# A change to a kernel

A Trainium2 kernel in raw Bass. Each change is traced through the code before it is run; then its result is given, and at the end why.

## The reference

~~~python
import numpy as np
import jax
import jax.numpy as jnp
def _softmax(x, axis=-1):
    return jax.nn.softmax(x, axis=axis)
def _gelu(x):
    return jax.nn.gelu(x, approximate=True)
def _silu(x):
    return jax.nn.silu(x)
def _sigmoid(x):
    return jax.nn.sigmoid(x)
def _layernorm(x, axis=-1, eps=1e-05):
    m = jnp.mean(x, axis=axis, keepdims=True)
    v = jnp.var(x, axis=axis, keepdims=True)
    return (x - m) / jnp.sqrt(v + eps)
def _scatter_add(tgt, idx, src, axis=0):
    return tgt.at[idx].add(src)
def _segment_sum(src, seg, n):
    return jax.ops.segment_sum(src, seg, n)
kernel_name = 'mk_adj_preln_d1_adj_r2_415518'
def setup_inputs(seed: int=0):
    np.random.seed(seed)
    _w = jnp.asarray
    def _rec_inputs():
        import jax
        import jax.numpy as jnp
        _gk = jax.random.key(seed)
        x = -0.0005207 + 1.001 * jax.random.normal(jax.random.fold_in(_gk, 1), (8192, 256), jnp.float32)
        _a = jax.random.bernoulli(jax.random.fold_in(_gk, 2), 0.000976562, (8192, 8192))
        _a = jnp.logical_or(_a, jnp.eye(8192, dtype=bool))
        _af = _a.astype(jnp.float32)
        _af = _af * jax.random.uniform(jax.random.fold_in(_gk, 3), (8192, 8192), jnp.float32, 0.05, 1)
        adj = _af
        return (x, adj)
    x, adj = _rec_inputs()
    def _L0_gnn_setup():
        import jax, jax.numpy as jnp
        import numpy as np
        N = 2048
        IN_F = 256
        OUT_F = 256
        key = jax.random.key(seed)
        k1, k2, k3, k4 = jax.random.split(key, 4)
        x = jax.random.normal(k1, (N, IN_F), dtype=jnp.float32)
        adj = jax.random.uniform(k2, (N, N), dtype=jnp.float32)
        bound = 1.0 / np.sqrt(IN_F)
        W = jax.random.uniform(k3, (OUT_F, IN_F), minval=-bound, maxval=bound, dtype=jnp.float32)
        b = jax.random.uniform(k4, (OUT_F,), minval=-bound, maxval=bound, dtype=jnp.float32)
        return {'x': x, 'adj': adj, 'W': W, 'b': b}
    _L0_gnn_all = _L0_gnn_setup()
    _L0_gnn_in = {k: v for k, v in _L0_gnn_all.items() if k in ('W', 'b')}
    del _L0_gnn_all
    return {'x': x, 'adj': adj, 'L0_gnn_W': _L0_gnn_in['W'], 'L0_gnn_b': _L0_gnn_in['b']}
def reference(x, adj, L0_gnn_W, L0_gnn_b):
    import jax
    import jax.numpy as jnp
    def _L0_gnn_ref(x, adj, W, b):
        import jax, jax.numpy as jnp
        import numpy as np
        N = 2048
        IN_F = 256
        OUT_F = 256
        adj_hat = adj + jnp.eye(adj.shape[0], dtype=adj.dtype)
        d = 1.0 / jnp.sqrt(adj_hat.sum(axis=1))
        norm_adj = d[:, None] * adj_hat * d[None, :]
        h = norm_adj @ x
        return h @ W.T + b
    h = jnp.maximum(_layernorm(x, axis=-1), 0.0)
    x = x + _L0_gnn_ref(h, adj, L0_gnn_W, L0_gnn_b)
    return x
_drawn_inputs = setup_inputs
def setup_inputs(seed=0):
    import zlib
    import numpy as np
    out = dict(_drawn_inputs(seed))
    spreads = {}
    factors = {}
    for name, (base, spread) in spreads.items():
        noise = np.random.default_rng([zlib.crc32(name.encode()), seed]).standard_normal(out[name].shape)
        drawn = base * np.exp(spread * noise) if base else spread * noise
        out[name] = jnp.asarray(drawn.astype(out[name].dtype))
    for name, factor in factors.items():
        out[name] = (out[name] * factor).astype(out[name].dtype)
    return out
~~~

## The kernel

This version passes the check below. Lines that stand in the diff are not repeated here, as marked.

~~~python
from contextlib import ExitStack
import concourse.bass as bass
from concourse import mybir
P = 128
N = 8192
F = 256
R = 512
C = R // P
BLOCKS = N // R
GROUP = 4
GROUPS = BLOCKS // GROUP
BODY = 4
AHEAD = C * BODY
ROW_BODIES = BLOCKS // BODY
LN_EPS = 1e-5
GW = 2 * F + 2
SUMMED = F + 2
SUM4, MIX4, MUL4 = "NNNN", "TNTN", "TTTT"
PASS1_LOOPS = [[(SUM4, 2), (SUM4, 2)], [(MIX4, 2), (SUM4, 2)], [(MIX4, 2), (MIX4, 2)], [(MIX4, 2), (MUL4, 2)]]
class Phase:
    def __init__(self, second, group, loops, bodies_before, t_before, rows_before, acc_before):
        self.second, self.group, self.loops = second, group, loops
        self.row0 = GROUP * group
        self.bodies = sum(n for _, n in loops)
        self.t_units = sum(kind.count("T") * n for kind, n in loops)
        self.n_units = sum(kind.count("N") * n for kind, n in loops)
        self.t_first = GROUP * group if second else 0
# ... lines 28 to 44 stand in the diff
        bodies += GROUP * ph.bodies
        t += GROUP * ph.t_units
# ... lines 47 to 52 stand in the diff
    PHASES = phases()
    FIRST, SECOND = PHASES[:GROUPS], PHASES[GROUPS:]
    base_dram = nc.dram_tensor("base_dram", (BLOCKS, P, C, F), f32)
    ctx = ExitStack()
    with ctx:
        def sb(name, shape, dt=f32):
            return ctx.enter_context(nc.sbuf_tensor(name, shape, dt))
        def pb(name, shape):
            return ctx.enter_context(nc.psum_tensor(name, shape, f32))
        def sem(name):
            return ctx.enter_context(nc.semaphore(name))
        G = sb("G", [P, N // P, GW], f32r)
        raw = [sb(f"raw{s}", [P, C, R]) for s in range(BODY)]
        a_hi = sb("a_hi", [P, C, R], f32r)
        a_lo = sb("a_lo", [P, C, R], f32r)
        wt = sb("wt", [P, 2, F])
        bias_all = sb("bias_all", [P, F])
        ident = sb("ident", [P, P])
        zeros = sb("zeros", [P, P], f32r)
        minus_half = sb("minus_half", [P, C])
        x_in = sb("x_in", [P, C, F])
        x_bias = sb("x_bias", [P, C, F])
        h = sb("h", [P, C, F])
        h_t = sb("h_t", [P, 2, R])
        stats = sb("stats", [P, C, 6])
        meanvar = sb("meanvar", [P, C, 2])
        var_eps = sb("var_eps", [P, C])
        rstd = sb("rstd", [P, C])
# ... lines 81 to 96 stand in the diff
        tile_used = sem("tile_used")
        const_in = sem("const_in")
        ident0 = sem("ident0")
        const_ready = sem("const_ready")
        x_here = sem("x_here")
        x_free = sem("x_free")
        stats_ready = sem("stats_ready")
        pool_step = sem("pool_step")
        h_ready = sem("h_ready")
        tr_ready = sem("tr_ready")
        ht_ready = sem("ht_ready")
        g_ready = sem("g_ready")
        g_used = sem("g_used")
        act_sums = sem("act_sums")
# ... lines 111 to 117 stand in the diff
        base_here = sem("base_here")
        acc_free = sem("acc_free")
        scaled_ready = sem("scaled_ready")
        out_ready = sem("out_ready")
        out_stored = sem("out_stored")
        pool_gate = sem("pool_gate")
        dve_gate = sem("dve_gate")
        def gate(eng, signal):
            eng.sem_inc(signal, 1)
        block = ctx.enter_context(nc.Block())
        @block.sync
        def _(sp):
            sp.dma_start(wt[:, :, :], w_t).then_inc(const_in, 16)
            sp.dma_start(bias_all[:, :], bias[0:1, :].broadcast_to([P, F])).then_inc(const_in, 16)
            def load(ph, row, kind, body, t0, n0, i):
                t, n = t0 + i * kind.count("T"), n0 + i * kind.count("N")
                for s, what in enumerate(kind):
                    unit = BODY * body + s
# ... lines 136 to 156 stand in the diff
            pool.memset(minus_half[:, :], -0.5)
            pool.memset(zeros[:, :].bitcast(f32), 0.0)
            pool.memset(G[:, :, F:F + 2].bitcast(f32), 1.0)
            pool.wait_ge(ident0, 1)
            pool.affine_select(out=ident[:, :], in_=ident[:, :], compare_op=ALU.not_equal, fill=1.0, base=0,
# ... lines 162 to 213 stand in the diff
            def units(ph, row, kind, body, t0, n0, i):
                t = ph.t_before + ph.t_units * row + t0 + i * kind.count("T")
                n = n0 + i * kind.count("N")
                for s, what in enumerate(kind):
                    act.wait_ge(raw_in[s], 16 * (body + 1))
                    if what == "T":
                        for b in range(C):
                            act.wait_ge(tile_used, C * t + b + 1)
                            nc.scalar.copy(a_hi[:, b, :], raw[s][:, b, :]).then_inc(act_done, 1)
                        t = t + 1
                    else:
                        for c in range(C // 2):
# ... lines 226 to 264 stand in the diff
                    if what == "T":
                        for b in range(C):
                            dve.wait_ge(act_done, AHEAD + C * (BODY * body + s) + b + 1)
                            nc.vector.tensor_tensor(a_lo[:, b, :], raw[s][:, b, :], a_hi[:, b, :].bitcast(f32),
                                                    ALU.subtract).then_inc(dve_done, 1)
                    else:
                        dve.wait_ge(raw_in[s], 16 * (body + 1))
# ... lines 272 to 411 stand in the diff
    from concourse.bass_utils import run_bass_kernel_spmd
    x, adj = np.asarray(x), np.asarray(adj)
    W, b = np.asarray(L0_gnn_W), np.asarray(L0_gnn_b)
    x_rows = np.ascontiguousarray(x.reshape(BLOCKS, C, P, F).transpose(0, 2, 1, 3))
    adj_t = np.ascontiguousarray(adj.reshape(BLOCKS, R, BLOCKS, C, P).transpose(0, 2, 4, 3, 1))
    adj_n = np.ascontiguousarray(adj.reshape(BLOCKS, C, P, BLOCKS, R).transpose(0, 3, 2, 1, 4))
    w_t = np.ascontiguousarray(W.T.reshape(2, P, F).transpose(1, 0, 2))
    bias = np.ascontiguousarray(b.reshape(1, F))
    given = {"x_rows": x_rows, "adj_t": adj_t, "adj_n": adj_n, "w_t": w_t, "bias": bias}
    nc = bacc.Bacc("TRN2", target_bir_lowering=False, num_devices=1)
    args = [nc.dram_tensor(name, a.shape, mybir.dt.from_np(a.dtype), kind="ExternalInput").ap()
            for name, a in given.items()]
    out = nc.dram_tensor("out_rows", x_rows.shape, mybir.dt.float32, kind="ExternalOutput").ap()
    gnn_kernel(nc, *args, out)
    r = run_bass_kernel_spmd(nc, [given], core_ids=[0])
    got = r.results[0]["out_rows"]
    return np.ascontiguousarray(got.transpose(0, 2, 1, 3).reshape(N, F))
~~~

## The check

Each version is built for the chip and then run in the instruction-level simulator with its race detector on. The run must end, and the outputs must be finite and agree with the reference within bounds. A version can fail by a data race, a semaphore race, a deadlock, NaN or inf, wrong values, a read of memory that it has not written, or a refusal by the build. The simulator fills memory that was never written with NaN and refuses most reads of bytes that still belong to an earlier tile.

## Change 1, to the kernel above

~~~diff
--- before.py
+++ after.py
@@ -28,17 +28,17 @@
         self.n_first = GROUP * group
         self.bodies_before, self.t_before = bodies_before, t_before
         self.rows_before, self.acc_before = rows_before, acc_before
-    def parts(self):
-        body = t = n = 0
-        for kind, count in self.loops:
-            yield kind, count, body, t, n
-            body += count
-            t += count * kind.count("T")
-            n += count * kind.count("N")
+    def loop(self, k, row):
+        before = self.loops[:k]
+        return [(kind, count, self.bodies_before + self.bodies * row + sum(n for _, n in before),
+                 sum(n * what.count("T") for what, n in before), sum(n * what.count("N") for what, n in before))
+                for kind, count in self.loops[k:k + 1]]
+    def at(self, row):
+        return self.row0 + row
 def phases():
     found, bodies, t, rows, acc = [], 0, 0, 0, 0
     plans = [(False, g, PASS1_LOOPS[g]) for g in range(GROUPS)]
-    plans += [(True, g, [(MUL4, GROUPS - g)]) for g in range(GROUPS)]
+    plans += [(True, g, [(MUL4, 1), (MUL4, GROUPS - g - 1)][:GROUPS - g]) for g in range(GROUPS)]
     for second, g, loops in plans:
         ph = Phase(second, g, loops, bodies, t, rows, acc)
         found.append(ph)
@@ -47,6 +47,11 @@
         rows += GROUP
         acc += GROUP if ph.t_units else 0
     return found
+def each_row(eng, plan, step):
+    for ph, behind in zip(plan, [*plan[1:], None]):
+        with eng.Fori(0, GROUP - 1) as row:
+            step(ph, row, ph, row + 1)
+        step(ph, GROUP - 1, behind, 0)
 def gnn_kernel(nc, x_rows, adj_t, adj_n, w_t, bias, out_rows):
     f32, f32r = mybir.dt.float32, mybir.dt.float32r
     ALU, ACT, AX = mybir.AluOpType, mybir.ActivationFunctionType, mybir.AxisListType.X
@@ -81,16 +86,16 @@
         newton = sb("newton", [P, C])
         sums = sb("sums", [P, C, BLOCKS])
         total = sb("total", [P, C])
-        total2 = sb("total2", [P, C])
+        d_row = sb("d_row", [P, C])
         d_all = sb("d_all", [P, N // P])
         part = sb("part", [P, C, SUMMED])
         g_all = sb("g_all", [P, C, F])
         base_in = x_in
         scaled = h
         result = g_all
-        acc = pb("acc", [P, C, 512])
-        tr_ps = pb("tr_ps", [P, 2, 512])
-        g_ps = pb("g_ps", [P, 2, 512])
+        acc = pb("acc", [P, 2 * C, 512])
+        tr_ps = acc[:, C:C + 2, :]
+        g_ps = acc[:, C + 2:C + 4, :]
         raw_in = [sem(f"raw_in{s}") for s in range(BODY)]
         act_done = sem("act_done")
         dve_done = sem("dve_done")
@@ -111,7 +116,8 @@
         sums_free = sem("sums_free")
         total_ready = sem("total_ready")
         d_ready = sem("d_ready")
-        dve_step = sem("dve_step")
+        stats_step = sem("stats_step")
+        g_added = sem("g_added")
         G_ready = sem("G_ready")
         base_ready = sem("base_ready")
         base_stored = sem("base_stored")
@@ -136,21 +142,22 @@
                     sp.wait_ge(act_done, C * unit + C)
                     sp.wait_ge(dve_done, C * unit + C)
                     if what == "T":
-                        src = adj_t[bass.ds(ph.row0 + row, 1), bass.ds(ph.t_first + t, 1), :, :, :]
+                        src = adj_t[bass.ds(ph.at(row), 1), bass.ds(ph.t_first + t, 1), :, :, :]
                         t = t + 1
                     else:
-                        src = adj_n[bass.ds(ph.row0 + row, 1), bass.ds(ph.n_first + n, 1), :, :, :]
+                        src = adj_n[bass.ds(ph.at(row), 1), bass.ds(ph.n_first + n, 1), :, :, :]
                         n = n + 1
                     sp.dma_start(raw[s][:, :, :], src.rearrange("a b p c j -> (a b p) c j")).then_inc(raw_in[s], 16)
             for ph in PHASES:
                 with sp.Fori(0, GROUP) as row:
                     if not ph.second:
-                        sp.wait_ge(x_free, ph.rows_before + row + 1)
-                        sp.dma_start(x_in[:, :, :], x_rows[bass.ds(ph.row0 + row, 1), :, :, :].rearrange(
+                        sp.wait_ge(x_free, ph.at(row) + 1)
+                        sp.dma_start(x_in[:, :, :], x_rows[bass.ds(ph.at(row), 1), :, :, :].rearrange(
                             "a p c f -> (a p) c f")).then_inc(x_here, 16)
-                    for kind, count, body0, t0, n0 in ph.parts():
-                        with sp.Fori(0, count) as i:
-                            load(ph, row, kind, ph.bodies_before + ph.bodies * row + body0 + i, t0, n0, i)
+                    for k in range(2):
+                        for kind, count, body, t0, n0 in ph.loop(k, row):
+                            with sp.Fori(0, count) as i:
+                                load(ph, row, kind, body + i, t0, n0, i)
         @block.gpsimd
         def _(pool):
             pool.memset(ident[:, :], 0.0).then_inc(ident0, 1)
@@ -162,52 +169,65 @@
                                pattern=[[-1, P]], channel_multiplier=1).then_inc(const_ready, 1)
             pool.wait_ge(const_ready, 1)
             pool.wait_ge(const_in, 32)
-            STEPS = 10
+            NORM_STEPS, ROW_STEPS = 6, 10
             def rsqrt(step, out, v):
                 step(pool.tensor_tensor(out, v, minus_half[:, :], ALU.pow))
                 step(pool.tensor_tensor(newton[:, :], out, out, ALU.mult))
                 step(pool.tensor_tensor(newton[:, :], newton[:, :], v, ALU.mult))
                 step(pool.tensor_scalar(newton[:, :], newton[:, :], -0.5, 1.5, ALU.mult, ALU.add))
                 return pool.tensor_tensor(out, out, newton[:, :], ALU.mult)
-            for ph in FIRST:
-                with pool.Fori(0, GROUP) as row:
-                    done = [0]
-                    at = ph.rows_before + row
-                    def step(ins):
-                        done[0] += 1
-                        ins.then_inc(pool_step, 1)
-                        pool.wait_ge(pool_step, at * STEPS + done[0])
-                        gate(pool, pool_gate)
-                    pool.wait_ge(stats_ready, at + 1)
+            bias_c = bias_all[:, :].rearrange("p (a f) -> p a f", a=1).broadcast_to([P, C, F])
+            def normalise(at, step):
+                pool.wait_ge(stats_ready, at + 1)
+                gate(pool, pool_gate)
+                step(pool.tensor_scalar(var_eps[:, :], meanvar[:, :, 1], LN_EPS, None, ALU.add))
+                step(rsqrt(step, rstd[:, :], var_eps[:, :]))
+                for c in range(C):
+                    last = pool.tensor_scalar(h[:, c, :], x_in[:, c, :], meanvar[:, c, 0:1], rstd[:, c:c + 1],
+                                              ALU.subtract, ALU.mult)
+                last.then_inc(h_ready, 1)
+            def add_bias():
+                pool.tensor_tensor(x_bias[:, :, :], x_in[:, :, :], bias_c, ALU.add).then_inc(x_free, 1)
+            def first(ph, row, behind, row_behind):
+                done = [0]
+                at = ph.at(row)
+                def step(ins):
+                    done[0] += 1
+                    ins.then_inc(pool_step, 1)
+                    pool.wait_ge(pool_step, NORM_STEPS + at * ROW_STEPS + done[0])
                     gate(pool, pool_gate)
-                    step(pool.tensor_scalar(var_eps[:, :], meanvar[:, :, 1], LN_EPS, None, ALU.add))
-                    step(rsqrt(step, rstd[:, :], var_eps[:, :]))
-                    for c in range(C):
-                        last = pool.tensor_scalar(h[:, c, :], x_in[:, c, :], meanvar[:, c, 0:1], rstd[:, c:c + 1],
-                                                  ALU.subtract, ALU.mult)
-                    last.then_inc(h_ready, 1)
-                    bias_c = bias_all[:, :].rearrange("p (a f) -> p a f", a=1).broadcast_to([P, C, F])
-                    pool.tensor_tensor(x_bias[:, :, :], x_in[:, :, :], bias_c, ALU.add).then_inc(x_free, 1)
-                    pool.wait_ge(total_ready, at + 1)
-                    rsqrt(step, total2[:, :], total[:, :]).then_inc(d_ready, 1)
-                    assert done[0] == STEPS
-                    pool.wait_ge(base_ready, at + 1)
-                    gate(pool, pool_gate)
-                    pool.dma_start(base_dram[bass.ds(at, 1), :, :, :].rearrange("a p c f -> (a p) c f"),
-                                   x_bias[:, :, :]).then_inc(base_stored, 16)
-                    pool.wait_ge(base_stored, 16 * at + 16)
-            for ph in SECOND:
-                with pool.Fori(0, GROUP) as row:
-                    at = ph.row0 + row
-                    pool.wait_ge(out_ready, at + 1)
-                    gate(pool, pool_gate)
-                    pool.dma_start(base_in[:, :, :], base_dram[bass.ds(at, 1), :, :, :].rearrange(
-                        "a p c f -> (a p) c f")).then_inc(base_here, 16)
-                    pool.wait_ge(out_ready, at + 2)
-                    gate(pool, pool_gate)
-                    pool.dma_start(out_rows[bass.ds(at, 1), :, :, :].rearrange("a p c f -> (a p) c f"),
-                                   result[:, :, :]).then_inc(out_stored, 16)
-                    pool.wait_ge(out_stored, 16 * at + 16)
+                pool.wait_ge(total_ready, at + 1)
+                rsqrt(step, d_row[:, :], total[:, :]).then_inc(d_ready, 1)
+                if not behind.second:
+                    normalise(behind.at(row_behind), step)
+                pool.wait_ge(base_ready, at + 1)
+                gate(pool, pool_gate)
+                pool.dma_start(base_dram[bass.ds(at, 1), :, :, :].rearrange("a p c f -> (a p) c f"),
+                               x_bias[:, :, :]).then_inc(base_stored, 16)
+                pool.wait_ge(base_stored, 16 * at + 16)
+                if not behind.second:
+                    add_bias()
+                    assert done[0] == ROW_STEPS
+            def second(ph, row, behind, row_behind):
+                at = ph.at(row)
+                pool.wait_ge(out_ready, at + 1)
+                gate(pool, pool_gate)
+                pool.dma_start(base_in[:, :, :], base_dram[bass.ds(at, 1), :, :, :].rearrange(
+                    "a p c f -> (a p) c f")).then_inc(base_here, 16)
+                pool.wait_ge(out_ready, at + 2)
+                gate(pool, pool_gate)
+                pool.dma_start(out_rows[bass.ds(at, 1), :, :, :].rearrange("a p c f -> (a p) c f"),
+                               result[:, :, :]).then_inc(out_stored, 16)
+                pool.wait_ge(out_stored, 16 * at + 16)
+            at_start = [0]
+            def start_step(ins):
+                at_start[0] += 1
+                ins.then_inc(pool_step, 1)
+                pool.wait_ge(pool_step, at_start[0])
+            normalise(0, start_step)
+            add_bias()
+            assert at_start[0] == NORM_STEPS
+            each_row(pool, PHASES, lambda ph, *rest: (second if ph.second else first)(ph, *rest))
         @block.scalar
         def _(act):
             act.sem_inc(act_done, AHEAD)
@@ -226,39 +246,35 @@
                             nc.scalar.activation(raw[s][:, c, :], raw[s][:, c, :], ACT.Copy,
                                                  accum_out=sums[:, c, bass.ds(n, 1)]).then_inc(act_done, 2)
                         n = n + 1
-            for ph in FIRST:
-                with act.Fori(0, GROUP) as row:
-                    at = ph.rows_before + row
-                    for k, (kind, count, body0, t0, n0) in enumerate(ph.parts()):
-                        if n0 == 0 and "N" in kind:
-                            act.wait_ge(sums_free, at + 1)
-                        with act.Fori(0, count) as i:
-                            units(ph, row, kind, ph.bodies_before + ph.bodies * row + body0 + i, t0, n0, i)
-                        if k == 0:
-                            act.wait_ge(tr_ready, at + 1)
-                            nc.scalar.activation(h_t[:, 0, :], tr_ps[:, 0, :], ACT.Relu)
-                            nc.scalar.activation(h_t[:, 1, :], tr_ps[:, 1, :], ACT.Relu).then_inc(ht_ready, 1)
-            for ph in SECOND:
-                with act.Fori(0, GROUP) as row:
-                    at = ph.row0 + row
-                    for kind, count, body0, t0, n0 in ph.parts():
-                        with act.Fori(0, count) as i:
-                            units(ph, row, kind, ph.bodies_before + ph.bodies * row + body0 + i, t0, n0, i)
+            def loops(ph, row, k):
+                for kind, count, body, t0, n0 in ph.loop(k, row):
+                    if k == 0 and not ph.second:
+                        act.wait_ge(sums_free, ph.at(row) + 1)
+                    with act.Fori(0, count) as i:
+                        units(ph, row, kind, body + i, t0, n0, i)
+            def step(ph, row, behind, row_behind):
+                at = ph.at(row)
+                loops(ph, row, 1)
+                if not ph.second:
+                    act.wait_ge(tr_ready, at + 1)
+                    nc.scalar.activation(h_t[:, 0, :], tr_ps[:, 0, :], ACT.Relu)
+                    nc.scalar.activation(h_t[:, 1, :], tr_ps[:, 1, :], ACT.Relu).then_inc(ht_ready, 1)
+                if behind:
+                    loops(behind, row_behind, 0)
+                if ph.second:
                     act.wait_ge(tile_used, C * (ph.t_before + ph.t_units * (row + 1)) + C)
                     act.wait_ge(out_ready, at + 1)
                     for c in range(C):
-                        nc.scalar.activation(scaled[:, c, :], acc[:, c, F:2 * F], ACT.Copy,
+                        nc.scalar.activation(scaled[:, c, :], acc[:, bass.ds(C * (row % 2) + c, 1), F:2 * F], ACT.Copy,
                                              scale=d_all[:, bass.ds(C * at + c, 1)]).then_inc(scaled_ready, 1)
+            loops(PHASES[0], 0, 0)
+            each_row(act, PHASES, step)
         @block.vector
         def _(dve):
             dve.sem_inc(dve_done, AHEAD)
             dve.sem_inc(acc_free, C)
             for buffer_free in (x_free, g_used, sums_free, out_ready):
                 dve.sem_inc(buffer_free, 1)
-            def steps(ph):
-                return 3 if ph.t_units else 2
-            def steps_before(ph):
-                return GROUP * sum(steps(p) for p in FIRST[:ph.group])
             def units(ph, row, kind, body, t0, n0, i):
                 n = n0 + i * kind.count("N")
                 for s, what in enumerate(kind):
@@ -272,140 +288,143 @@
                         nc.vector.tensor_reduce(sums[:, C // 2:C, bass.ds(n, 1)], raw[s][:, C // 2:C, :], AX,
                                                 ALU.add).then_inc(dve_done, C)
                         n = n + 1
-            for ph in FIRST:
-                with dve.Fori(0, GROUP) as row:
-                    done = [0]
-                    at = ph.rows_before + row
-                    def step(ins):
-                        done[0] += 1
-                        ins.then_inc(dve_step, 1)
-                        dve.wait_ge(dve_step, steps_before(ph) + row * steps(ph) + done[0])
-                    dve.wait_ge(x_here, 16 * at + 16)
+            def loops(ph, row, k):
+                for kind, count, body, t0, n0 in ph.loop(k, row):
+                    with dve.Fori(0, count) as i:
+                        units(ph, row, kind, body + i, t0, n0, i)
+            def statistics(at):
+                dve.wait_ge(x_here, 16 * at + 16)
+                for c in range(C):
+                    last = nc.vector.bn_stats(stats[:, c, :], x_in[:, c, :])
+                last.then_inc(stats_step, 1)
+                dve.wait_ge(stats_step, at + 1)
+                gate(dve, dve_gate)
+                for c in range(C):
+                    last = nc.vector.bn_aggr(meanvar[:, c, :], stats[:, c, :])
+                last.then_inc(stats_ready, 1)
+            def row_sums(ph, row):
+                row_done = AHEAD + C * BODY * (ph.bodies_before + ph.bodies * (row + 1))
+                dve.wait_ge(act_done, row_done)
+                dve.wait_ge(dve_done, row_done)
+                nc.vector.tensor_reduce(total[:, :], sums[:, :, 0:ph.n_units], AX, ALU.add).then_inc(sums_free, 1)
+                dve.wait_ge(sums_free, ph.at(row) + 2)
+                if ph.t_units:
+                    dve.wait_ge(tile_used, C * (ph.t_before + ph.t_units * (row + 1)) + C)
                     for c in range(C):
-                        last = nc.vector.bn_stats(stats[:, c, :], x_in[:, c, :])
-                    step(last)
-                    gate(dve, dve_gate)
-                    for c in range(C):
-                        last = nc.vector.bn_aggr(meanvar[:, c, :], stats[:, c, :])
-                    last.then_inc(stats_ready, 1)
-                    for kind, count, body0, t0, n0 in ph.parts():
-                        with dve.Fori(0, count) as i:
-                            units(ph, row, kind, ph.bodies_before + ph.bodies * row + body0 + i, t0, n0, i)
-                    row_done = AHEAD + C * BODY * (ph.bodies_before + ph.bodies * (row + 1))
-                    dve.wait_ge(act_done, row_done)
-                    dve.wait_ge(dve_done, row_done)
-                    nc.vector.tensor_reduce(total[:, :], sums[:, :, 0:ph.n_units], AX, ALU.add).then_inc(sums_free, 1)
-                    dve.wait_ge(sums_free, at + 2)
-                    if ph.t_units:
-                        dve.wait_ge(tile_used, C * (ph.t_before + ph.t_units * (row + 1)) + C)
-                        for c in range(C):
-                            nc.vector.tensor_copy(part[:, c, :], acc[:, c, 0:SUMMED]).then_inc(acc_free, 1)
-                        dve.wait_ge(acc_free, C * (ph.acc_before + row + 2))
-                        nc.vector.scalar_tensor_tensor(out=total[:, :], in0=part[:, :, F], scalar=1.0,
-                                                       in1=total[:, :], op0=ALU.add, op1=ALU.add).then_inc(total_ready, 1)
-                    else:
-                        nc.vector.tensor_scalar(total[:, :], total[:, :], 1.0, None, ALU.add).then_inc(total_ready, 1)
-                    dve.wait_ge(d_ready, at + 1)
-                    step(nc.vector.tensor_copy(d_all[:, bass.ds(C * at, C)], total2[:, :]))
-                    dve.wait_ge(g_ready, at + 1)
-                    for c in range(C):
-                        g_c = g_ps[:, c // 2, F * (c % 2):F * (c % 2) + F]
-                        nc.vector.tensor_scalar(g_all[:, c, :], g_c, total2[:, c:c + 1], None, ALU.mult)
-                        last = nc.vector.tensor_scalar(G[:, bass.ds(C * at + c, 1), 0:F], g_c, total2[:, c:c + 1], None, ALU.mult)
-                    last.then_inc(g_used, 1)
-                    dve.wait_ge(g_used, at + 2)
-                    nc.vector.tensor_tensor(G[:, bass.ds(C * at, C), F + 2:GW], g_all[:, :, :],
-                                            G[:, bass.ds(C * at, C), 0:F].bitcast(f32), ALU.subtract).then_inc(G_ready, 1)
-                    if ph.t_units:
-                        step(nc.vector.tensor_tensor(g_all[:, :, :], g_all[:, :, :], part[:, :, 0:F], ALU.add))
-                    dve.wait_ge(x_free, at + 2)
-                    for c in range(C):
-                        last = nc.vector.scalar_tensor_tensor(out=x_bias[:, c, :], in0=g_all[:, c, :],
-                                                              scalar=total2[:, c:c + 1], in1=x_bias[:, c, :],
-                                                              op0=ALU.mult, op1=ALU.add)
-                    last.then_inc(base_ready, 1)
-                    assert done[0] == steps(ph)
-            for ph in SECOND:
-                with dve.Fori(0, GROUP) as row:
-                    at = ph.row0 + row
-                    for kind, count, body0, t0, n0 in ph.parts():
-                        with dve.Fori(0, count) as i:
-                            units(ph, row, kind, ph.bodies_before + ph.bodies * row + body0 + i, t0, n0, i)
-                    dve.wait_ge(base_here, 16 * at + 16)
-                    for c in range(C):
-                        dve.wait_ge(scaled_ready, C * at + c + 1)
-                        nc.vector.scalar_tensor_tensor(out=scaled[:, c, :], in0=acc[:, c, 0:F],
-                                                       scalar=d_all[:, bass.ds(C * at + c, 1)], in1=scaled[:, c, :],
-                                                       op0=ALU.mult, op1=ALU.add).then_inc(acc_free, 1)
+                        nc.vector.tensor_copy(part[:, c, :], acc[:, c, 0:SUMMED]).then_inc(acc_free, 1)
                     dve.wait_ge(acc_free, C * (ph.acc_before + row + 2))
-                    nc.vector.tensor_tensor(result[:, :, :], scaled[:, :, :], base_in[:, :, :],
-                                            ALU.add).then_inc(out_ready, 1)
+                    nc.vector.scalar_tensor_tensor(out=total[:, :], in0=part[:, :, F], scalar=1.0, in1=total[:, :],
+                                                   op0=ALU.add, op1=ALU.add).then_inc(total_ready, 1)
+                else:
+                    nc.vector.tensor_scalar(total[:, :], total[:, :], 1.0, None, ALU.add).then_inc(total_ready, 1)
+            def finish_first(ph, row):
+                at = ph.at(row)
+                dve.wait_ge(d_ready, at + 1)
+                nc.vector.tensor_copy(d_all[:, bass.ds(C * at, C)], d_row[:, :])
+                dve.wait_ge(g_ready, at + 1)
+                for c in range(C):
+                    g_c = g_ps[:, c // 2, F * (c % 2):F * (c % 2) + F]
+                    nc.vector.tensor_scalar(g_all[:, c, :], g_c, d_row[:, c:c + 1], None, ALU.mult)
+                    last = nc.vector.tensor_scalar(G[:, bass.ds(C * at + c, 1), 0:F], g_c, d_row[:, c:c + 1], None, ALU.mult)
+                last.then_inc(g_used, 1)
+                dve.wait_ge(g_used, at + 2)
+                nc.vector.tensor_tensor(G[:, bass.ds(C * at, C), F + 2:GW], g_all[:, :, :],
+                                        G[:, bass.ds(C * at, C), 0:F].bitcast(f32), ALU.subtract).then_inc(G_ready, 1)
+                if ph.t_units:
+                    nc.vector.tensor_tensor(g_all[:, :, :], g_all[:, :, :], part[:, :, 0:F], ALU.add).then_inc(g_added, 1)
+                    dve.wait_ge(g_added, ph.acc_before + row + 1)
+                dve.wait_ge(x_free, at + 2)
+                for c in range(C):
+                    last = nc.vector.scalar_tensor_tensor(out=x_bias[:, c, :], in0=g_all[:, c, :],
+                                                          scalar=d_row[:, c:c + 1], in1=x_bias[:, c, :],
+                                                          op0=ALU.mult, op1=ALU.add)
+                last.then_inc(base_ready, 1)
+            def finish_second(ph, row):
+                at = ph.at(row)
+                dve.wait_ge(base_here, 16 * at + 16)
+                for c in range(C):
+                    dve.wait_ge(scaled_ready, C * at + c + 1)
+                    nc.vector.scalar_tensor_tensor(out=scaled[:, c, :], in0=acc[:, bass.ds(C * (row % 2) + c, 1), 0:F],
+                                                   scalar=d_all[:, bass.ds(C * at + c, 1)], in1=scaled[:, c, :],
+                                                   op0=ALU.mult, op1=ALU.add).then_inc(acc_free, 1)
+                dve.wait_ge(acc_free, C * (ph.acc_before + row + 2))
+                nc.vector.tensor_tensor(result[:, :, :], scaled[:, :, :], base_in[:, :, :],
+                                        ALU.add).then_inc(out_ready, 1)
+            def step(ph, row, behind, row_behind):
+                loops(ph, row, 1)
+                if not ph.second:
+                    row_sums(ph, row)
+                    if not behind.second:
+                        statistics(behind.at(row_behind))
+                if behind:
+                    loops(behind, row_behind, 0)
+                (finish_second if ph.second else finish_first)(ph, row)
+            statistics(0)
+            loops(PHASES[0], 0, 0)
+            each_row(dve, PHASES, step)
         @block.tensor
         def _(pe):
             pe.sem_inc(tile_used, C)
             pe.wait_ge(const_ready, 1)
             pe.wait_ge(const_in, 32)
-            def products(ph, kind, body, t0, i):
-                t = t0 + i * kind.count("T")
+            def mm(out, stationary, moving, start=False):
+                return nc.tensor.matmul(out, stationary, moving, start=start, stop=False, skip_group_check=True)
+            def open_banks(bank, freed):
+                for c in range(C):
+                    pe.wait_ge(acc_free, freed + c + 1)
+                    mm(acc[:, bank + c, 0:2], zeros[:, :], zeros[:, 0:2], start=True)
+            def products(ph, kind, bank, body, t):
                 for s in [s for s, what in enumerate(kind) if what == "T"]:
                     for b in range(C):
-                        k = C * (ph.t_first + t) + b
+                        Gb = G[:, bass.ds(C * (ph.t_first + t) + b, 1), :]
                         pe.wait_ge(dve_done, AHEAD + C * (BODY * body + s) + b + 1)
                         for c in range(C):
-                            hi = a_hi[:, b, P * c:P * c + P]
-                            lo = a_lo[:, b, P * c:P * c + P]
+                            hi, lo = a_hi[:, b, P * c:P * c + P], a_lo[:, b, P * c:P * c + P]
                             if ph.second:
-                                Gk = G[:, bass.ds(k, 1), :]
-                                pe_mm(acc[:, c, 0:F], hi, Gk[:, :, 0:F])
-                                pe_mm(acc[:, c, F:2 * F], hi, Gk[:, :, F + 2:GW])
-                                last = pe_mm(acc[:, c, 0:F], lo, Gk[:, :, 0:F])
+                                mm(acc[:, bank + c, 0:F], hi, Gb[:, :, 0:F])
+                                mm(acc[:, bank + c, F:2 * F], hi, Gb[:, :, F + 2:GW])
+                                last = mm(acc[:, bank + c, 0:F], lo, Gb[:, :, 0:F])
                             else:
-                                Gk = G[:, bass.ds(k, 1), :]
-                                pe_mm(acc[:, c, 0:SUMMED], hi, Gk[:, :, 0:SUMMED])
-                                pe_mm(acc[:, c, 0:F], hi, Gk[:, :, F + 2:GW])
-                                last = pe_mm(acc[:, c, 0:SUMMED], lo, Gk[:, :, 0:SUMMED])
+                                mm(acc[:, c, 0:SUMMED], hi, Gb[:, :, 0:SUMMED])
+                                mm(acc[:, c, 0:F], hi, Gb[:, :, F + 2:GW])
+                                last = mm(acc[:, c, 0:SUMMED], lo, Gb[:, :, 0:SUMMED])
                         last.then_inc(tile_used, 1)
                     t = t + 1
-                return last
-            def pe_mm(out, stationary, moving, start=False):
-                return nc.tensor.matmul(out, stationary, moving, start=start, stop=False, skip_group_check=True)
-            def open_banks(count):
-                for c in range(C):
-                    pe.wait_ge(acc_free, count + c + 1)
-                    pe_mm(acc[:, c, 0:2], zeros[:, :], zeros[:, 0:2], start=True)
+            def loops(ph, row, k, bank):
+                for kind, count, body, t0, n0 in ph.loop(k, row):
+                    if "T" in kind:
+                        with pe.Fori(0, count) as i:
+                            products(ph, kind, bank, body + i, t0 + i * kind.count("T"))
             for ph in FIRST:
+                if ph.group:
+                    pe.wait_ge(G_ready, GROUP * ph.group)
                 with pe.Fori(0, GROUP) as row:
-                    at = ph.rows_before + row
+                    at = ph.at(row)
+                    if ph.t_units:
+                        open_banks(0, C * (ph.acc_before + row))
+                    loops(ph, row, 0, 0)
                     pe.wait_ge(h_ready, at + 1)
                     for k in range(2):
                         for c in range(C):
                             last = nc.tensor.transpose(tr_ps[:, k, P * c:P * c + P], h[:, c, P * k:P * k + P], ident[:, :])
                     last.then_inc(tr_ready, 1)
-                    if ph.t_units:
-                        open_banks(C * (ph.acc_before + row))
-                        if ph.group:
-                            pe.wait_ge(G_ready, GROUP * ph.group)
-                    parts = list(ph.parts())
-                    for j, (kind, count, body0, t0, n0) in enumerate(parts):
-                        if "T" in kind:
-                            with pe.Fori(0, count) as i:
-                                products(ph, kind, ph.bodies_before + ph.bodies * row + body0 + i, t0, i)
-                        if j == 0:
-                            pe.wait_ge(ht_ready, at + 1)
-                            pe.wait_ge(g_used, at + 1)
-                            for c in range(C):
-                                for k in range(2):
-                                    last = nc.tensor.matmul(g_ps[:, c // 2, F * (c % 2):F * (c % 2) + F],
-                                                            h_t[:, k, P * c:P * c + P], wt[:, k, :],
-                                                            start=(k == 0), stop=(k == 1))
-                            last.then_inc(g_ready, 1)
-            pe.wait_ge(G_ready, BLOCKS)
+                    loops(ph, row, 1, 0)
+                    pe.wait_ge(ht_ready, at + 1)
+                    pe.wait_ge(g_used, at + 1)
+                    for c in range(C):
+                        for k in range(2):
+                            last = nc.tensor.matmul(g_ps[:, c // 2, F * (c % 2):F * (c % 2) + F],
+                                                    h_t[:, k, P * c:P * c + P], wt[:, k, :],
+                                                    start=(k == 0), stop=(k == 1))
+                    last.then_inc(g_ready, 1)
+            pe.wait_ge(acc_free, C * (SECOND[0].acc_before + 1))
             for ph in SECOND:
-                with pe.Fori(0, GROUP) as row:
-                    open_banks(C * (ph.acc_before + row))
-                    for kind, count, body0, t0, n0 in ph.parts():
-                        with pe.Fori(0, count) as i:
-                            products(ph, kind, ph.bodies_before + ph.bodies * row + body0 + i, t0, i)
+                with pe.Fori(0, GROUP // 2) as pair:
+                    for side in range(2):
+                        row = 2 * pair + side
+                        open_banks(C * side, C * (ph.acc_before + row - 1))
+                        loops(ph, row, 0, C * side)
+                        loops(ph, row, 1, C * side)
 def kernel(x, adj, L0_gnn_W, L0_gnn_b):
     import numpy as np
     import concourse.bacc as bacc
~~~

### Trace

1. Hunks in order.
   - Phase: `parts` becomes `loop(k, row)` and `at(row)`. SECOND plans split as (MUL4,1), (MUL4,rest), and group 3 keeps one loop. `each_row` is new.
   - Buffers: `total2` becomes `d_row`. `acc` grows to 8 banks, with `tr_ps` on banks 4-5 and `g_ps` on banks 6-7. `dve_step` is replaced by `stats_step` and `g_added`.
   - SP: the same loads, indexed through `loop`.
   - Pool: `normalise` of the next row moves before the `base_ready` wait, and `add_bias` after the base store. The step counts become 6 and 10.
   - ACT: the loop k=0 of the next row moves before the scaling of this row, and the relu comes after loop 1.
   - DVE: `statistics` of the next row and its loop 0 move before `finish_first`/`finish_second`.
   - PE: `G_ready` is waited for once per FIRST group, transposes follow loop 0, and SECOND alternates banks by side. The wait for `G_ready` 16 is gone.

2. PSUM space. `acc` is [P, 8, 512] fp32, 8 x 2 KiB = 16 KiB per partition, exactly all of PSUM. `tr_ps` and `g_ps` are now slices of it, so no other PSUM tensor is needed. `d_row` replaces `total2` at equal size, so SBUF does not grow.

3. Pool step counts. At the start there is 1 for var_eps, 4 inside `rsqrt` and 1 for its result: 6 = NORM_STEPS. In a row, `rsqrt` into `d_row` makes 4 steps, and its final op increments `d_ready` instead. `normalise` adds 6, giving 10 = ROW_STEPS. Row 0 waits run from 7 to 16 and row 1 starts at 17. The last FIRST row makes only 4 steps, and nothing waits on `pool_step` after it. The counts agree.

4. Is x_in safe while the next row is prefetched? SP waits `x_free >= at+1`. The initial DVE increment lets row 0 load. `add_bias` of row 0 makes it 2, so row 1 loads after Pool has issued its reads of row 0, and the completion increment is on the last of them. `bn_stats` of row 0 precedes `stats_ready` 1, which Pool waited for. x_in is covered. x_bias: `add_bias` of row 1 follows the wait for `base_stored` 16, so the store of row 0 has landed.

5. Is h safe under the same prefetch? Writer: Pool in `normalise(at+1)`, `pool.tensor_scalar(h[:, c, :], ...)`. Reader: PE, `nc.tensor.transpose(tr_ps..., h[:, c, ...])` for row `at`, signalled by `tr_ready`. The old order put the h write of row 1 after `base_ready` 1, which DVE gives only after `g_ready` 1 from PE, so the transposes of row 0 were covered.
   In the new order, Pool's waits before writing h of row 1 are `total_ready` 1, its own `pool_step` values and `stats_ready` 2.
   - `total_ready` 1 comes from `row_sums(FIRST[0], 0)`. It waits act_done and dve_done at 16 + 16*4 = 80, and t_units is 0, so there is no tile_used wait.
   - act_done 80 is reached at the end of loop 1 of row 0. ACT's `act.wait_ge(tr_ready, at + 1)` comes after `loops(ph, row, 1)`, so those increments do not depend on PE.
   - `stats_ready` 2 comes from `statistics(1)`, which waits `x_here` 32. SP issues that load after `x_free` 2 and the loads of row 0, which wait only for act_done and dve_done.
   No wait on this path comes from PE after `h_ready` 1. The read of h for row 0 and the write for row 1 are unordered. Real time normally gives PE a long lead, but no semaphore states it. The engines are independent, and the Trainium skill's architecture page calls unsynchronised access to the same memory a real hazard.

6. Does this gap close in other rows? At row 2 the chain contains loop 1 of ACT for row 1, which follows its wait for `tr_ready` 1. That covers the transposes of row 0, not those of row 1, so it is one row short. In group 1 row_sums waits for tile_used, but loop 1 there is SUM4. PE's products are all in loop 0, before the transposes, so the gap stays. In groups 2 and 3 loop 1 has T units, and the final tile_used comes after the transposes in PE order, which closes it there. The pair in group 0 row 0 is the earliest.

7. h_t and tr_ps. ACT writes h_t of row 1 after `tr_ready` 2. PE issues those transposes after the g matmuls of row 0, and matmuls complete in order as the TensorE page states, so h_t is ordered. PE waits `ht_ready` 1 before the g matmuls, so tr_ps of row 0 has been read before it is rewritten. g_ps is protected by `g_used`.

8. The boundary from group 0 to group 1 on DVE. `step(FIRST[0], 3, FIRST[1], 0)` runs `loops(behind, 0, 0)` before `finish_first(ph, 3)`. Loop 0 of group 1 is (MIX4, 2), four T units. PE stands at `pe.wait_ge(G_ready, 4)` before row 0 of group 1, and only finish_first of rows 0, 1 and 2 have run, so G_ready is 3.
   ACT copies T unit 0 with tile_used at its initial 4. T unit 1 waits `tile_used >= C*1+0+1` = 5, which only PE's products can give. DVE waits in slot s=2 for act_done 9 above the body's base, while ACT has given 8. So PE waits for DVE, DVE for ACT and ACT for PE. That is a certain cycle, met after four rows.

9. SECOND, briefly. Row 0 loop 0 uses G blocks 0 to 3, ready since group 1. Its loop 1 waits on dve_done from units issued after `finish_first` of row 15, so the missing `G_ready` 16 is covered by DVE's queue order. Side 1 opens banks 4-7 after those products, so g_ps has been read. `open_banks` of row 2 waits acc_free C*(acc_before+1)+c+1, which is row 0's frees beyond the initial C. These hold.

10. DVE without `dve_step`. The copy into d_all is read later only by SECOND, many ordered instructions away. `g_added` for row `at` waits acc_before+row+1, matching one increment per T row. No fault here.

11. Weighing. There are two faults. The unordered h pair is present from row 0 to row 1 on every schedule, because no semaphore path exists, and a race detector working from ordering should report it when Pool first rewrites h. The cycle of step 8 is equally certain but needs rows 0 to 3 to run first. The forecast is a data race on h; the hang would be the result if the detector accepted the time lead of PE.

Verdict before the run: it fails with a data race (chance of passing: 3 in 100).

### Result

The version failed with a data race.

~~~text
RaceCondition: Single-core race (core 0)
WRITE(h) without proper synchronization with prior op READ(h) which is PE instruction #1, but this WRITE is only synchronized with PE instructions through #0.
Prior Instruction I-8017 :  PE Matmult wait:S[h_ready]>=R[PE_tmp_8014] out=[dt.float32@acc_set+2048:[[4096, 128], [1, 128]]] in=[dt.float32@ident_set:[[128, 128], [1, 128]], dt.float32@h_set:[[1024, 128], [1, 128]]] start_tensor_calc=True stop_tensor_calc=True is_transpose=True tile_size=(128, 128) tile_position=(0, 0) 
Current Instruction I-1415 :  PL TensorScalarPtr out=[dt.float32@h_set:[[1024, 128], [1, 256]]] in=[dt.float32@x_in_set:[[1024, 128], [1, 256]], dt.float32@meanvar_set:[[8, 128], [1, 1]], dt.float32@rstd_set:[[4, 128], [1, 1]]] op0=AluOpType.subtract reverse0=False op1=AluOpType.mult reverse1=False apply_transpose=False is_tensor_scalar_addr=False is_scalar_tensor_tensor=False is_tensor_tensor_scan=False negate_second_output=False 
~~~

## Trying a fix

Step 5 found this fault: "Current Instruction I-1415" is Pool's write of `h` from `normalise`, "Prior Instruction I-8017" a PE transpose reading `h`; Pool knows PE only through #0. Pool must wait for `tr_ready`. Step 8's cycle is also mended: PE waits for each G block instead of the group.

~~~diff
--- before.py
+++ after.py
@@ -200,4 +200,5 @@
                 rsqrt(step, d_row[:, :], total[:, :]).then_inc(d_ready, 1)
                 if not behind.second:
+                    pool.wait_ge(tr_ready, at + 1)
                     normalise(behind.at(row_behind), step)
                 pool.wait_ge(base_ready, at + 1)
@@ -376,4 +377,5 @@
             def products(ph, kind, bank, body, t):
                 for s in [s for s, what in enumerate(kind) if what == "T"]:
+                    pe.wait_ge(G_ready, ph.t_first + t + 1)
                     for b in range(C):
                         Gb = G[:, bass.ds(C * (ph.t_first + t) + b, 1), :]
@@ -397,6 +399,4 @@
                             products(ph, kind, bank, body + i, t0 + i * kind.count("T"))
             for ph in FIRST:
-                if ph.group:
-                    pe.wait_ge(G_ready, GROUP * ph.group)
                 with pe.Fori(0, GROUP) as row:
                     at = ph.at(row)
~~~

`tr_ready` at+1 follows the last transpose of row at, so `h` is free, and those transposes need nothing from Pool's next `normalise`. At row 4, T units 0 to 2 need `G_ready` 1 to 3, already given. DVE can then subtract unit 3 and run `finish_first` of row 3, which gives the 4 that PE's last product wants. Later groups use blocks 0 to 3 in loop 0. The remaining risk is a third fault in the boundary to SECOND. Chance of passing: 80 in 100.

The patched version passed the check.

The pass confirms that `tr_ready` orders Pool's `h` write; the patched version was not run on a chip. The `G_ready` hunks remove step 8's cycle by the code, but no run tested them alone. The patch cures the fault and keeps the prefetch, giving up the overlap of the `var_eps` and `rstd` steps with PE's transposes. "Pool must wait for `tr_ready`" is too strict: `g_ready` also follows the transposes.

## Why change 1 failed

Before the change, Pool's wait for `base_ready` carried PE's completion, through `g_ready` and DVE, to the next write of `h`. The deciding rule comes from the message and the Trainium skill's architecture overview: engines run independently, and unsynchronised access to the same memory is a hazard. In groups 0 and 1, nothing in the changed code makes Pool's write wait until PE's transposes have read `h`. Whether the bytes would in fact be spoilt on a chip was not run.

The trace in hindsight. The forecast of a data race was right. Step 5 decided it by following every Pool wait back and finding none that PE signals after its transposes; its counts 80 and 32 hold.

Step 1's "once per FIRST group" is too wide: `if ph.group:` leaves group 0 without a wait for `G_ready`.

The "long lead" of step 5 and the "time lead" of step 11 are guesses that no run measured.

The failing run settles the race only. Step 8's cycle follows from the code (`G_ready` 3 against 4, `tile_used` 4 against 5), but no run showed it. Step 9's reliance on DVE queue order for the missing `G_ready` 16 remains untested: the patched version waits for `G_ready` in SECOND too.

To carry over. When a producer's next-row write is moved ahead of a wait, trace whether that wait also carried the completion of another engine's reads of the same buffer. Check each kind of row separately, because a chain that covers rows with products in the later loop may miss rows without them.
